# A change to a kernel

A Trainium2 kernel in Tile. Each change is traced through the code before it is run; then its result is given, and at the end why.

## The inputs

From the reference program:

~~~python
kernel_name = 'mk_adaln_attn_ffn_d2_seqx_r4_0cb072'
~~~

The reference program's inputs, by name, type and shape:

~~~text
x: float32 [8, 512, 256]
condB_tauraws: float32 [8]
cond_256: float32 [8, 64]
condB_bn2: float32 [8]
cond_1024: float32 [8, 256]
itok_B_0_7: int32 [8]
itok_B_0_6: int32 [8]
L0_cond_tau_ctx: float32 []
L0_cond_Wg: float32 [256, 512]
L0_cond_bg: float32 [256]
L0_cond_Wn1: float32 [64, 256]
L0_cond_bn1: float32 [64]
L0_cond_Wsoma: float32 [256, 256]
L0_cond_bsoma: float32 [256]
L0_cond_Wtemp: float32 [256, 256]
L0_cond_btemp: float32 [256]
L0_cond_Wout: float32 [256, 256]
L0_cond_gamma: float32 [256]
L0_cond_beta: float32 [256]
L0_attn_W_in: float32 [1024, 256]
L0_attn_conv_w: float32 [512, 1, 4]
L0_attn_conv_b: float32 [512]
L0_attn_W_x: float32 [96, 512]
L0_attn_W_dt: float32 [512, 64]
L0_attn_b_dt: float32 [512]
L0_attn_A_raw: float32 [16, 512]
L0_attn_D: float32 [512]
L0_attn_W_out: float32 [256, 512]
L0_cond2_weight: float32 [8, 256, 256]
L0_cond2_bias: float32 [8, 256]
L0_ffn_Wg: float32 [256, 8]
L0_ffn_bg: float32 [8]
L0_ffn_W1: float32 [8, 256, 512]
L0_ffn_b1: float32 [8, 512]
L0_ffn_W2: float32 [8, 512, 256]
L0_ffn_b2: float32 [8, 256]
L1_cond_wi: float32 [1024, 256]
L1_cond_wo: float32 [256, 1024]
L1_cond_common_wi_a: float32 [16, 256]
L1_cond_common_wi_b: float32 [1024, 16]
L1_cond_common_wo_a: float32 [16, 1024]
L1_cond_common_wo_b: float32 [256, 16]
L1_cond_experts_wi_a: float32 [8, 16, 256]
L1_cond_experts_wi_b: float32 [8, 1024, 16]
L1_cond_experts_wo_a: float32 [8, 16, 1024]
L1_cond_experts_wo_b: float32 [8, 256, 16]
L1_attn_Wq: float32 [512, 256]
L1_attn_Wk: float32 [512, 256]
L1_attn_Wv: float32 [2048, 256]
L1_cond2_down_w: float32 [8, 256, 128]
L1_cond2_down_b: float32 [8, 128]
L1_cond2_up_w: float32 [8, 128, 256]
L1_cond2_up_b: float32 [8, 256]
L1_cond2_ln_g: float32 [8, 256]
L1_cond2_ln_b: float32 [8, 256]
L1_ffn_Wg: float32 [256, 32]
L1_ffn_W1: float32 [32, 256, 128]
L1_ffn_W2: float32 [32, 128, 256]
L1_ffn_W3: float32 [32, 256, 128]
L1_ffn_Ws1: float32 [256, 256]
L1_ffn_Ws2: float32 [256, 256]
L1_ffn_Ws3: float32 [256, 256]
~~~

## The kernel

This version passes the check below. Parts that the changes do not touch are left out, as marked.

~~~python
from contextlib import ExitStack, nullcontext
import numpy as np
import concourse.bass as bass
import concourse.tile as tile
from concourse import mybir
from concourse.masks import make_identity
from concourse._compat import with_exitstack
F32 = mybir.dt.float32
I32 = mybir.dt.int32
AF = mybir.ActivationFunctionType
ALU = mybir.AluOpType
AX = mybir.AxisListType
PSUM = bass.MemoryType.PSUM
P = 128
NB = 8
T = 512
C = 256
KC = C // P
EPS = 1e-5
U32 = mybir.dt.uint32
BF16 = mybir.dt.bfloat16
TS = 256
FAR = float(1 << 20)
E2, K2 = 8, 2
E4, K4, CAP4 = 32, 4, 2048
RW2, RW4 = C + 2 * K2, C + 2 * K4
# ... lines 27 to 33 stand in the diff
    ("tau", 9), ("bn2c", 1), ("fbg", 8), ("bg", 2), ("bsoma", 2), ("btemp", 2), ("gamma", 2),
    ("beta", 2), ("bn1", 1), ("convw", 16), ("convb", 4), ("bdt", 4), ("D", 4), ("A", 64),
    ("blend", 16),
):
    _COLS[_name] = (_n, _n + _w)
    _n += _w
NCOLS = _n
@with_exitstack
def adaln_attn_ffn_kernel(ctx: ExitStack, tc: tile.TileContext, d: dict, out: bass.AP):
    nc = tc.nc
    ts = bass.ts
    const = ctx.enter_context(tc.tile_pool(name="const", bufs=1))
    ident = const.tile([P, P], F32, tag="ident", name="ident")
    make_identity(nc, ident)
    onesdiv = const.tile([P, P], F32, tag="onesdiv", name="onesdiv")
    nc.vector.memset(onesdiv, 1.0 / C)
    one = const.tile([P, 1], F32, tag="one", name="one")
    nc.vector.memset(one, 1.0)
    epst = const.tile([P, 1], F32, tag="epst", name="epst")
    nc.vector.memset(epst, EPS)
    ids = const.tile([1, 2 * NB], I32, tag="ids", name="ids")
    nc.sync.dma_start(ids[:, 0:NB], d["id7"])
    nc.sync.dma_start(ids[:, NB : 2 * NB], d["id6"])
    cols = const.tile([P, NCOLS], F32, tag="cols", name="cols")
    nc.sync.dma_start(cols, d["cols"])
    def col(name, i=0, n=1, p=P):
        a = _COLS[name][0] + i
        return cols[:p, a : a + n]
    def mm(o, pairs):
        for i, (lhsT, rhs) in enumerate(pairs):
            nc.tensor.matmul(o, lhsT, rhs, start=(i == 0), stop=(i == len(pairs) - 1))
    def rep(a, n):
        return a[:, None, :].to_broadcast([a.shape[0], n, a.shape[1]])
    def dynamic(b, which):
        return nc.sync.value_load(ids[0:1, which * NB + b : which * NB + b + 1], min_val=0, max_val=7)
    def layernorm(pool, ps_tile, o, bufs=1):
        mean = ps_tile()
        mm(mean, [(onesdiv, o[:, k, :]) for k in range(KC)])
        cen = pool.tile([P, KC, T], F32, tag="ln_c", name="ln_c", bufs=bufs)
        nc.vector.tensor_tensor(cen, o, rep(mean, KC), ALU.subtract)
        yield 1
        sq = pool.tile([P, KC, T], F32, tag="ln_q", name="ln_q", bufs=bufs)
        nc.gpsimd.tensor_tensor(sq, cen, cen, ALU.mult)
        var = ps_tile()
        mm(var, [(onesdiv, sq[:, k, :]) for k in range(KC)])
        rstd = pool.tile([P, T], F32, tag="ln_r", name="ln_r", bufs=bufs)
        nc.scalar.activation(rstd, var, AF.Sqrt, bias=epst)
        nc.vector.reciprocal(rstd, rstd)
        return cen, rstd
    def softmax(pool, lg, E, scale):
        mx = pool.tile([P, 4], F32, tag="sm_m", name="sm_m")
        nc.vector.tensor_reduce(mx, lg, AX.X, ALU.max)
        pr = pool.tile([P, 4, E], F32, tag="sm_p", name="sm_p")
        nc.vector.tensor_tensor(pr, lg, mx[:, :, None].to_broadcast([P, 4, E]), ALU.subtract)
        nc.scalar.activation(pr, pr, AF.Exp, scale=scale)
        sm = pool.tile([P, 4], F32, tag="sm_s", name="sm_s")
        nc.vector.tensor_reduce(sm, pr, AX.X, ALU.add)
        nc.vector.reciprocal(sm, sm)
        nc.vector.tensor_tensor(pr, pr, sm[:, :, None].to_broadcast([P, 4, E]), ALU.mult)
        return pr
    dram = ctx.enter_context(tc.tile_pool(name="dram", bufs=1, space=bass.MemoryType.DRAM))
# ... lines 95 to 103 left out
    nc.vector.tensor_scalar(later, iota_t, iota_p, -1.0, ALU.is_lt, ALU.mult)
    zeros = dram.tile([P, 16 * (C + 8)], F32, name="zeros", tag="zeros")
    fills = []
    def table(name, n, w, zero=True):
# ... lines 108 to 111 left out
        for i in range(n // (16 * P)):
            fills.append((v[i], zeros[:, 0 : 16 * w]))
        return t
    def last_of(engine):
        return next(i for i in reversed(nc.cur_bb.bb.instructions) if i.engine == engine)
    def filling(pieces):
        first = E2 * len(GROUPS[0]) * T // (16 * P)
        z = const.tile([P, 132], F32, tag="z", name="z")
        nc.vector.memset(z, 0.0)
        nc.sync.dma_start(zeros.rearrange("p (r f) -> p r f", f=132), z[:, None, :].to_broadcast([P, 32, 132]))
        for n, c in enumerate(pieces):
            if fills and n % 4 == 1 and (n > 44 or n < 4 * first):
# ... lines 124 to 129 stand in the diff
            out=table_, out_offset=bass.IndirectOffsetOnAxis(ap=idx, axis=0), in_=src, in_offset=None,
            bounds_check=n - 1, oob_is_err=False,
        )
        if group in members:
            tc.declare_no_dep(i.ins, group=group, reason="unique rows")
# ... lines 135 to 140 stand in the diff
            tc.add_manual_dep(f.ins, m.name, SYNC)
        return f.ins
    def load_after(f, to, src):
        i = nc.sync.dma_start(to, src).ins
        tc.add_manual_dep(i, f.name, SYNC)
        return i
    def behind(ins):
        return tc.issue_after(ins) if ins is not None else nullcontext()
    def interleave(gens, skew):
        gens, active, step = iter(gens), [], 0
        while True:
            g = next(gens, None) if step % skew == 0 else None
            if g is not None:
# ... lines 154 to 156 left out
            for g in list(active):
                c = next(g, None)
                if c is None:
# ... lines 160 to 163 left out
    def Counts(pool, E):
        t = pool.tile([P, NB + 1, E], F32, tag="counts", name="counts")
        nc.vector.memset(t[:, 0, :], 0.0)
        return t
    def dispatch(b, c, ti, dest0, counts, pool, ps_tile, ps_turn, E, K, cap, tab, group):
# ... lines 169 to 178 left out
        with nc.allow_low_precision("zeros and ones"):
            nc.vector.tensor_reduce(sel, oh.rearrange("p a k e -> p a e k"), AX.X, ALU.add)
        for h in range(2):
            pt = ps_turn()
            for a in range(2):
                for k in range(KC):
                    nc.tensor.transpose(pt[:, C * a + P * k : C * a + P * (k + 1)], c[:, k, ts(2 * h + a, P)], ident)
            nc.any.tensor_copy(row[:, 2 * h : 2 * h + 2, 0:C], pt.rearrange("p (a c) -> p a c", a=2))
        yield 2
        pt = ps_tile()
# ... lines 189 to 196 left out
        nc.vector.tensor_tensor(oh, oh, pos[:, :, None, :].to_broadcast([P, 4, K, E]), ALU.mult)
        pk = pool.tile([P, 4, K], F32, tag="pk", name="pk")
        nc.vector.tensor_reduce(pk, oh, AX.X, ALU.add)
        sl = pool.tile([P, 4, K], F32, tag="sl", name="sl")
        nc.vector.tensor_scalar(sl, pk, float(cap), FAR, ALU.is_gt, ALU.mult)
# ... lines 202 to 208 left out
    def schedule(total, pool, ps_tile, E, cap, NT):
# ... lines 210 to 214 left out
        nc.vector.tensor_scalar(edge, iota_e[:, 0 : cap // TS], float(TS), None, ALU.mult)
        nc.vector.tensor_tensor(
            ge, n[:, :, None].to_broadcast([P, E, cap // TS]), edge[:, None, :].to_broadcast([P, E, cap // TS]), ALU.is_gt)
        nc.vector.tensor_reduce(nt, ge, AX.X, ALU.add)
        end = pool.tile([P, E], F32, tag="sc_e", name="sc_e")
        nc.vector.tensor_tensor_scan(end, one.to_broadcast([P, E]), nt, 0.0, ALU.mult, ALU.add)
        start = pool.tile([P, E], F32, tag="sc_s", name="sc_s")
        nc.vector.tensor_tensor(start, end, nt, ALU.subtract)
        te = pool.tile([P, 2], F32, tag="sc_te", name="sc_te")
        nc.vector.tensor_scalar(end, end, iota_p, None, ALU.is_le)
        nc.vector.tensor_reduce(te[:, 0:1], end, AX.X, ALU.add)
        nc.vector.scalar_tensor_tensor(start, start, iota_p, start, ALU.is_le, ALU.mult)
        nc.vector.tensor_reduce(te[:, 1:2], start, AX.X, ALU.max)
        nc.vector.tensor_tensor(te[:, 1:2], iota_p, te[:, 1:2], ALU.subtract)
        nc.vector.scalar_tensor_tensor(te[:, 1:2], te[:, 0:1], float(cap // TS), te[:, 1:2], ALU.mult, ALU.add)
        nc.vector.tensor_scalar(te[:, 1:2], te[:, 1:2], float(E * cap // TS - 1), None, ALU.min)
        dg = pool.tile([P, P], F32, tag="sc_dg", name="sc_dg")
        nc.vector.tensor_scalar(dg, ident, te[:, 0:1], float(C), ALU.mult, ALU.mult)
        pt = ps_tile()
        mm(pt[:, 0:NT], [(onesdiv, dg[:, 0:NT])])
# ... lines 235 to 237 left out
        mm(pr[0:1, 0:NT], [(te[:, 1:2], ident[:, 0:NT])])
        rows = pool.tile([1, 2 * NT], I32, tag="sc_row", name="sc_row")
        nc.vector.tensor_scalar(rows[:, 0:NT], teb[0:1, :], float(E - 1), None, ALU.min)
        nc.vector.tensor_copy(rows[:, NT : 2 * NT], pr[0:1, 0:NT])
        return rows, teb
    def tokens_in(pool, ps_tile, xt, bufs=3):
        pt = ps_tile()
        for k in range(KC):
            for j in range(2):
                nc.tensor.transpose(pt[:, TS * k + P * j : TS * k + P * (j + 1)], xt[:, j, ts(k, P)], ident)
        xT = pool.tile([P, KC, TS], F32, tag="xT", name="xT", bufs=bufs)
        nc.scalar.copy(xT.rearrange("p k t -> p (k t)"), pt)
        return xT
    def tokens_out(pool, xt, ys, te, K, tok, n, group):
        m = pool.tile([P, 2, K], F32, tag="to_m", name="to_m", bufs=3)
        nc.vector.scalar_tensor_tensor(m, xt[:, :, C : C + K], te, xt[:, :, C + K : C + 2 * K], ALU.is_equal, ALU.mult)
        dst = pool.tile([P, 2], F32, tag="to_d", name="to_d", bufs=3)
        nc.vector.tensor_reduce(dst, m, AX.X, ALU.add)
# ... lines 256 to 259 left out
    def gather(r, b, pool, yts, wts, K, tok, f, tags=(("tg", 2), ("tacc", 2))):
        tokv = tok.rearrange("(t p k) c -> t p k c", p=P, k=K)
        for a in range(4):
            g = pool.tile([P, K, C], F32, tag=tags[0][0], name="tg", bufs=tags[0][1])
            load_after(f, g, tokv[4 * r + a])
            acc = pool.tile([P, C], F32, tag=tags[1][0], name="tacc", bufs=tags[1][1])
            nc.scalar.activation(acc, g[:, 0, :], AF.Identity, scale=wts[:, b, a, 0:1])
            for k in range(1, K):
                nc.vector.scalar_tensor_tensor(acc, g[:, k, :], wts[:, b, a, k : k + 1], acc, ALU.mult, ALU.add)
            for k in range(KC):
                nc.tensor.transpose(yts[k][:, ts(a, P)], acc[:, ts(k, P)], ident)
        return yts
    def split3(pool, src, outs, p0, p1):
# ... lines 273 to 281 stand in the diff
    wts4 = const.tile([P, NB, 4, K4], F32, tag="wts4", name="wts4")
    three = const.tile([96, 32], BF16, tag="three", name="three")
    nc.vector.tensor_tensor(three, ident[0:96, 0:32], ident[0:96, 32:64], ALU.add)
    nc.vector.tensor_tensor(three, three, ident[0:96, 64:96], ALU.add)
    def dests(K):
        t = const.tile([P, 4, K], F32, tag=f"dest{K}", name="dest")
        nc.gpsimd.iota(t, pattern=[[P * K, 4], [1, K]], base=-(1 << 20), channel_multiplier=K,
                       allow_small_or_imprecise_dtypes=True)
        return t
    dest2, dest4 = dests(K2), dests(K4)
    xa = [dram.tile([P, KC, T], F32, name=f"xa{b}", tag=f"xa{b}") for b in range(NB)]
    xb = [dram.tile([P, KC, T], F32, name=f"xb{b}", tag=f"xb{b}") for b in range(NB)]
    tab2, tok2 = [], []
    def tables():
        for q, bs in enumerate(GROUPS):
            tab2.append(table(f"tab2_{q}", E2 * len(bs) * T, RW2))
            tok2.append(table(f"tok2_{q}", len(bs) * T * K2, C, zero=False))
        return table("tab4", E4 * CAP4, RW4), table("tok4", NB * T * K4, C)
    done = set()
    def thread_x(wp, wk, ps):
# ... lines 302 to 305 left out
        def gx():
            return ps.tile([P, T], F32, tag="gx", name="gx", bufs=2)
        rows = {}
        def get_row(b):
            t = wk.tile([P, KC, T], F32, tag="x", name="x")
            nc.sync.dma_start(t, d["x"][b])
            rows[b] = t
        get_row(0)
        Wn1 = load("Wn1", [P, KC, 64])
        Wn2 = load("Wn2", [64, 8])
        Wg = load("Wg", [P, 2 * KC, C])
        Wsoma = load("Wsoma", [P, KC, C])
        Wtemp = load("Wtemp", [P, KC, C])
        Wout = load("Wout", [P, KC, C])
        W_in = load("W_in", [P, KC, 1024])
        W_x = load("W_x", [P, 4, 96])
        W_dt = load("W_dt", [64, 512])
        W_out = load("W_out", [P, 4, C])
        alpha = wp.tile([P, 9], F32, tag="alpha", name="alpha")
        nc.scalar.activation(alpha, col("tau", 0, 9), AF.Sigmoid, scale=-1.0)
        A = wp.tile([P, 16, 4], F32, tag="Aexp", name="Aexp")
        nc.scalar.activation(A, col("A", 0, 64).rearrange("p (j n) -> p j n", j=16), AF.Exp)
        nc.vector.tensor_scalar(A, A, -1.0, None, ALU.mult)
        blend = wp.tile([P, KC, 8], F32, tag="blend", name="blend")
        bm = wp.tile([P, KC], F32, tag="bm", name="bm")
        nc.vector.tensor_reduce(bm, col("blend", 0, 16).rearrange("p (k e) -> p k e", k=KC), AX.X, ALU.max)
        nc.vector.tensor_tensor(
            blend, col("blend", 0, 16).rearrange("p (k e) -> p k e", k=KC),
            bm[:, :, None].to_broadcast([P, KC, 8]), ALU.subtract,
        )
        nc.scalar.activation(blend, blend, AF.Exp)
        nc.vector.tensor_reduce(bm, blend, AX.X, ALU.add)
        nc.vector.reciprocal(bm, bm)
        nc.vector.tensor_tensor(blend, blend, bm[:, :, None].to_broadcast([P, KC, 8]), ALU.mult)
        wb = wp.tile([P, 8], F32, tag="wb", name="wb")
        cb = wp.tile([P, 4], F32, tag="cb", name="cb")
        def prepare():
            for k in range(KC):
                nc.vector.tensor_reduce(bm[:, k : k + 1], Wout[:, k, :], AX.X, ALU.add)
                nc.vector.tensor_scalar(bm[:, k : k + 1], bm[:, k : k + 1], 1.0 / C, None, ALU.mult)
                nc.vector.tensor_scalar(Wout[:, k, :], Wout[:, k, :], bm[:, k : k + 1], None, ALU.subtract)
            pt = gx()
            for j in range(8):
                mm(pt[:, j : j + 1], [(W_in[:, k, ts(j, P)], col("beta", k)) for k in range(KC)])
            nc.vector.tensor_copy(wb, pt[:, 0:8])
            for k in range(KC):
                nc.vector.tensor_scalar(W_in[:, k, :], W_in[:, k, :], col("gamma", k), None, ALU.mult)
            for j in range(4):
                nc.vector.scalar_tensor_tensor(
                    cb[:, j : j + 1], wb[:, j : j + 1], col("convw", 4 * j + 3), col("convb", j), ALU.mult, ALU.add)
        xps = []
        for i in range(2):
            t = wp.tile([P, T + 3], F32, tag=f"xp{i}", name=f"xp{i}")
            nc.gpsimd.memset(t[:, 0:3], 0.0)
# ... lines 360 to 399 stand in the diff
                        tr, alpha[:, 1 + i : 2 + i].to_broadcast([P, T]), gm[:, k, :], 0.0, ALU.mult, ALU.add)
                    if i == 0:
                        nc.vector.tensor_scalar(temporal[:, k, :], tr, blend[:, k, 0:1], None, ALU.mult)
# ... lines 403 to 496 stand in the diff
        def states(g):
            return quads[:, g].rearrange("k n c -> k (n c)")
        packs = [dram.tile([4, P, 2, T], F32, name=f"pack{i}", tag=f"pack{i}") for i in range(2)]
        xzs = [dram.tile([P, 4, 2, T], F32, name=f"xzs{i}", tag=f"xzs{i}") for i in range(2)]
        got, B4s = {}, {}
        def get_pack(b, j, k):
            t = wk.tile([P, 2, T], F32, tag="pack", name="packed", bufs=5)
            src = packs[b % 2][j, 32 * k : 32 * k + 32]
            nc.sync.dma_start(t, src[None].to_broadcast([4, 32, 2, T]))
            got[b, j, k] = t
        def get_B4(b, g):
            pt = gx()
            mm(pt, [(states(g), rows[b])])
            t = wk.tile([P, T], F32, tag="B4", name="B4", bufs=4)
            nc.scalar.copy(t, pt)
            B4s[b, g] = t
        fold = wp.tile([P, 32], F32, tag="fold", name="fold")
# ... lines 514 to 607 stand in the diff
        cap = n * T
        def g():
            return ps.tile([P, T], F32, tag="g", name="g", bufs=2)
        def acc():
            return ps.tile([P, T], F32, tag="acc", name="acc", bufs=2)
        with ExitStack() as ph:
            wp = ph.enter_context(tc.tile_pool(name=f"w2_{q}", bufs=1))
            pr2 = ph.enter_context(ExitStack())
            wk = pr2.enter_context(tc.tile_pool(name=f"r2_{q}", bufs=2))
            FC = 4
            fWg = wp.tile([P, KC, E2], F32, tag="fWg", name="fWg")
            nc.sync.dma_start(fWg, d["fWg"])
            counts = Counts(wp, E2)
            def route(r, b):
                x = wk.tile([P, KC, T], F32, tag="x2", name="x2")
                nc.sync.dma_start(x, xa[b])
# ... lines 624 to 626 left out
                cb = wk.tile([P, KC], F32, tag="cb", name="cb")
                nc.sync.dma_start(cb, d["c2b"][bass.ds(s, 1)].rearrange("s p k -> p (s k)"))
                c2 = wk.tile([P, KC, T], F32, tag="c2", name="c2")
                for e in range(KC):
                    pt = g()
                    mm(pt, [(cw[:, k, ts(e, P)], x[:, k, :]) for k in range(KC)])
                    nc.vector.tensor_scalar(c2[:, e, :], pt, cb[:, e : e + 1], None, ALU.add)
# ... lines 634 to 636 left out
                for a in range(4):
                    mm(lp[:, a, :], [(c2[:, k, ts(a, P)], fWg[:, k, :]) for k in range(KC)])
                lg = wk.tile([P, 4, E2], F32, tag="lg", name="lg")
                nc.vector.tensor_tensor(lg, lp, rep(col("fbg", 0, 8), 4), ALU.add)
# ... lines 641 to 651 left out
                nc.vector.tensor_tensor(wts2[:, b], top[:, :, 0:K2], sm[:, :, None].to_broadcast([P, 4, K2]), ALU.mult)
                for _ in dispatch(r, c2, ti, dest2, counts, wk, g, acc, E2, K2, cap, tab, f"tab2_{q}"):
                    yield 4
                yield 4
            for r, b in enumerate(bs):
                yield from route(r, b)
# ... lines 658 to 660 left out
            wk = ph.enter_context(tc.tile_pool(name=f"k2_{q}", bufs=2))
            NT = (n * T * K2 + E2 * (TS - 1)) // TS
            tiles, teb = schedule(counts[:, n, :], wp, g, E2, cap, NT)
            yield 10
            last = []
# ... lines 666 to 699 left out
        with ExitStack() as ph:
            wk = ph.enter_context(tc.tile_pool(name=f"k3_{q}", bufs=1))
            H = 8
# ... lines 703 to 804 left out
    def top4(wp, wk, ps):
# ... lines 806 to 811 left out
        def ps_tile():
            return ps.tile([P, T], F32, tag="gx", name="g4", bufs=2)
        xs = []
        counts = Counts(wp, E4)
        def route(b):
            x = wp.tile([P, KC, T], F32, tag=f"x{b}", name=f"x{b}")
            nc.sync.dma_start(x, xb[b])
            xs.append(x)
# ... lines 820 to 827 left out
            mm(pt, [(dw[:, k, :], x[:, k, :]) for k in range(KC)])
            z = wk.tile([P, T], F32, tag="z", name="z")
            nc.scalar.activation(z, pt, AF.Relu, bias=av[:, 0:1])
            yield 1
            y = wk.tile([P, KC, T], F32, tag="y", name="y4")
            for e in range(KC):
                pt = ps_tile()
                mm(pt, [(uw[:, ts(e, P)], z)])
                nc.vector.scalar_tensor_tensor(y[:, e, :], pt, av[:, 1 + e : 2 + e], x[:, e, :], ALU.add, ALU.add)
            yield 1
            c, rstd = yield from layernorm(wk, ps_tile, y, bufs=2)
            yield 1
            for k in range(KC):
                nc.vector.scalar_tensor_tensor(c[:, k, :], c[:, k, :], av[:, 3 + k : 4 + k], rstd, ALU.mult, ALU.mult)
# ... lines 842 to 845 left out
            for a in range(4):
                mm(lp[:, a, :], [(c[:, k, ts(a, P)], gW[:, k, :]) for k in range(KC)])
# ... lines 848 to 854 left out
            yield from dispatch(b, c, ti, dest4, counts, wk, ps_tile, ps_tile, E4, K4, CAP4, tab4, "tab4")
            yield 1
            yp = [ps.tile([P, T], F32, tag=t, name="y4p") for t in ("yp", "c4")]
            for f in range(KC):
                pa = ps_tile()
                mm(pa, [(sh["Ws1"][:, k, ts(f, P)], c[:, k, :]) for k in range(KC)])
                pb = ps_tile()
                mm(pb, [(sh["Ws3"][:, k, ts(f, P)], c[:, k, :]) for k in range(KC)])
                a = wk.tile([P, T], F32, tag="a", name="a4", bufs=2)
                nc.scalar.activation(a, pa, AF.Silu)
                nc.vector.tensor_tensor(a, a, pb, ALU.mult)
                for k in range(KC):
                    nc.tensor.matmul(yp[k], sh["Ws2"][:, f, ts(k, P)], a, start=(f == 0), stop=(f == KC - 1))
                yield 1
            for k in range(KC):
                nc.vector.tensor_tensor(x[:, k, :], x[:, k, :], yp[k], ALU.add)
        return route, xs, counts
    with ExitStack() as ph:
        pps = ph.enter_context(ExitStack())
        psx = pps.enter_context(tc.tile_pool(name="psx", bufs=1, space=PSUM))
# ... lines 875 to 882 stand in the diff
            while not done.issuperset(bs):
                next(X, 0)
            then = GROUPS[q + 1]
            nx = ny = 0.0
            for c in thread_y(q, bs, psy):
                ny += c
                while not done.issuperset(then) and nx / (len(then) * XROW) < ny / span(bs):
                    nx += next(X, 0)
        for _ in X:
            pass
        assert not fills
        px.close()
        wp = ph.enter_context(tc.tile_pool(name="w4", bufs=1))
        pr4 = ph.enter_context(ExitStack())
        route, xs, counts = top4(wp, pr4.enter_context(tc.tile_pool(name="k4", bufs=2)), psx)
        bs = GROUPS[-1]
        R = interleave((route(b) for b in range(NB - 1)), 5)
        nx = ny = 0.0
        for c in thread_y(len(GROUPS) - 1, bs, psy):
            ny += c
            while nx is not None and nx / ((NB - 1) * P4ROW) < ny / span(bs):
                c = next(R, None)
                nx = None if c is None else nx + c
        for _ in R:
            pass
        for _ in route(NB - 1):
# ... lines 909 to 912 left out
        wk = ph.enter_context(tc.tile_pool(name="t4", bufs=2))
        ps = ph.enter_context(tc.tile_pool(name="ps4", bufs=1, space=PSUM))
        def ps_tile():
            return ps.tile([P, T], F32, tag="g", name="g4", bufs=8)
        NT = (NB * T * K4 + E4 * (TS - 1)) // TS
        rows, teb = schedule(counts[:, NB, :], wp, ps_tile, E4, CAP4, NT)
        last = []
        tab4v = tab4.rearrange("(v p j) f -> v p (j f)", p=P, j=2)
        def expert_tile(i):
            with behind(last[-5] if i > 4 else None):
                te = nc.sync.value_load(rows[0:1, i : i + 1], min_val=0, max_val=E4 - 1)
                v = nc.sync.value_load(rows[0:1, NT + i : NT + i + 1], min_val=0, max_val=E4 * CAP4 // TS - 1)
# ... lines 925 to 927 left out
                last.append(load_after(
# ... lines 929 to 933 left out
            for j in range(2):
                mm(pab[:, ts(j, TS)], [(w[:, TS * j + P * k : TS * j + P * (k + 1)], xT[:, k, :]) for k in range(KC)])
            a = wk.tile([P, TS], F32, tag="ea", name="ea", bufs=3)
            nc.scalar.activation(a, pab[:, 0:TS], AF.Silu)
            nc.vector.tensor_tensor(a, a, pab[:, TS : 2 * TS], ALU.mult)
            yield 1
            py = ps_tile()
            for j in range(2):
                mm(py[:, ts(j, C)], [(a[:, ts(j, P)], w[:, 512:768])])
# ... lines 943 to 945 left out
        for _ in interleave((expert_tile(i) for i in range(NT)), 1):
# ... lines 947 to 962 left out
def _layouts(i):
# ... lines 964 to 967 left out
    rows = lambda v: np.broadcast_to(np.asarray(v).reshape(1, -1), (P, np.asarray(v).size))
    bn1 = np.zeros((P, 1), np.float32)
# ... lines 970 to 1043 left out
~~~

## The check

Each version is built for the chip and then run in the instruction-level simulator with its race detector on. The run must end, and the outputs must be finite and agree with the reference within bounds. A version can fail by a data race, a semaphore race, a deadlock, NaN or inf, wrong values, a read of memory that it has not written, or a refusal by the build. The simulator fills memory that was never written with NaN and refuses most reads of bytes that still belong to an earlier tile. Tile gives a tile its slot at its first write; tiles of one tag take their slots in the order in which the code first writes them, while other ready work may be reordered; a deadlock over slots is found when the kernel is built.

## Change 1, to the kernel above

~~~diff
--- before.py
+++ after.py
@@ -27,7 +27,7 @@
 FW = 1024 + 1024 + C + 4
 GROUPS = [[0], [1, 2], [3, 4, 5], [6, 7]]
 NEX = 4
-XROW, YROW, YGROUP, YTILE, P4ROW = 269.0, 242.0, 20.0, 9.0, 10.0
+XROW, YROW, YGROUP, YTILE, P4ROW = 256.0, 242.0, 20.0, 9.0, 10.0
 _COLS = {}
 _n = 0
 for _name, _w in (
@@ -124,6 +124,18 @@
                 to, src = fills.pop(0)
                 tc.add_manual_dep(nc.sync.dma_start(to, src).ins, last_of(mybir.EngineType.DVE).name, SYNC)
             yield c
+    def in_order(X):
+        last = {}
+        while True:
+            n = len(nc.cur_bb.bb.instructions)
+            c = next(X, None)
+            for i in nc.cur_bb.bb.instructions[n:]:
+                if i.engine in last:
+                    tc.add_manual_dep(i, last[i.engine].name, NOSYNC)
+                last[i.engine] = i
+            if c is None:
+                return
+            yield c
     members = {}
     def scatter(table_, idx, src, n, group):
         i = nc.gpsimd.indirect_dma_start(
@@ -135,6 +147,12 @@
         tc.add_to_no_dep_group(group, i.ins)
         members.setdefault(group, []).append(i.ins)
     SYNC = mybir.DependencyInfo(mybir.DependencyClass.Sync, mybir.DependencyReason.DATA)
+    NOSYNC = mybir.DependencyInfo(mybir.DependencyClass.NoSync, mybir.DependencyReason.DATA)
+    def follow(i, before):
+        tc.add_manual_dep(i.ins, before.name, NOSYNC)
+    def chain(matmuls):
+        for a, b in zip(matmuls, matmuls[1:]):
+            follow(b, a.ins)
     def fence(group):
         f = nc.gpsimd.memset(const.tile([1, 8], F32, tag=f"fence_{group}", name="fence"), 0.0)
         for m in members[group]:
@@ -273,9 +291,13 @@
         r = pool.tile([P, T], F32, tag="tr", name="s3_r", bufs=2)[p0:p1, :]
         m = pool.tile([P, T], BF16, tag="s3_m", name="s3_m")[p0:p1, :]
         nc.scalar.copy(outs[0], src)
+        yield
         nc.vector.tensor_tensor(r, src, outs[0], ALU.subtract)
+        yield
         nc.scalar.copy(m, r)
+        yield
         nc.gpsimd.tensor_tensor(r, r, m, ALU.subtract)
+        yield
         nc.scalar.copy(outs[1], m)
         nc.scalar.copy(outs[2], r)
     wts2 = const.tile([P, NB, 4, K2], F32, tag="wts2", name="wts2")
@@ -360,40 +382,69 @@
             xps.append(t)
         m3 = wp.tile([72, T], BF16, tag="m3", name="m3")
         nc.gpsimd.memset(m3, 0.0)
-        def head_a(b):
+        def head(b):
             x = rows[b]
-            pt = gx()
-            mm(pt[:64, :], [(Wn1[:, k, :], x[:, k, :]) for k in range(KC)])
+            p0 = gx()
+            mm(p0[:64, :], [(Wn1[:, k, :], x[:, k, :]) for k in range(KC)])
+            yield
             h1 = wk.tile([64, T], F32, tag="sg", name="h1", bufs=2)
-            nc.scalar.activation(h1, pt[:64, :], AF.Gelu, bias=col("bn1", p=64))
-            yield 3
-            pt = gx()
-            mm(pt[:8, :], [(Wn2, h1)])
-            m8 = wk.tile([8, T], F32, tag="tr", name="m8", bufs=2)
-            nc.scalar.activation(m8, pt[:8, :], AF.Sigmoid, bias=col("bn2c", p=8))
-            split3(wk, m8, [m3[0:8, :], m3[32:40, :], m3[64:72, :]], 0, 8)
-            yield 4
+            nc.scalar.activation(h1, p0[:64, :], AF.Gelu, bias=col("bn1", p=64))
+            yield
+            p0 = gx()
+            mm(p0[:8, :], [(Wn2, h1)])
+            yield
+            m8 = wk.tile([8, T], F32, tag="dt", name="m8")
+            nc.scalar.activation(m8, p0[:8, :], AF.Sigmoid, bias=col("bn2c", p=8))
+            split = split3(wk, m8, [m3[0:8, :], m3[32:40, :], m3[64:72, :]], 0, 8)
+            next(split)
             ct = wk.tile([P, KC, T], F32, tag="ct", name="ct")
-            for k in range(KC):
+            def context(k):
                 nc.vector.tensor_tensor_scan(
                     ct[:, k, :], alpha[:, 0:1].to_broadcast([P, T]), x[:, k, :], 0.0, ALU.mult, ALU.add)
-                yield 1.3
-            gated = wk.tile([P, KC, T], F32, tag="gated", name="gated")
-            for e in range(KC):
+            context(0)
+            yield
+            next(split)
+            context(1)
+            yield
+            next(split)
+            def gate(e):
                 pt = gx()
                 mm(pt, [(Wg[:, k, ts(e, P)], x[:, k, :]) for k in range(KC)]
                    + [(Wg[:, KC + k, ts(e, P)], ct[:, k, :]) for k in range(KC)])
+                return pt
+            def sigmoid(pt, e, name):
                 sg = wk.tile([P, T], F32, tag="sg", name="sg", bufs=2)
-                nc.scalar.activation(sg, pt, AF.Sigmoid, bias=col("bg", e))
-                nc.gpsimd.tensor_tensor(gated[:, e, :], x[:, e, :], sg, ALU.mult)
-            yield 4
-            temporal = wk.tile([P, KC, T], F32, tag="ct", name="temporal")
-            for i in range(8):
+                nc.scalar.activation(sg, pt, AF.Sigmoid, bias=col(name, e))
+                return sg
+            gated = wk.tile([P, KC, T], F32, tag="gated", name="gated")
+            p0 = gate(0)
+            yield
+            next(split)
+            s0 = sigmoid(p0, 0, "bg")
+            p1 = gate(1)
+            yield
+            next(split, None)
+            nc.gpsimd.tensor_tensor(gated[:, 0, :], x[:, 0, :], s0, ALU.mult)
+            s1 = sigmoid(p1, 1, "bg")
+            yield
+            nc.gpsimd.tensor_tensor(gated[:, 1, :], x[:, 1, :], s1, ALU.mult)
+            def modulation(i):
                 pt = gx()
                 mm(pt, [(three[0:72, i : i + 1].to_broadcast([72, P]), m3)])
+                return pt
+            p0 = modulation(0)
+            yield
+            temporal = wk.tile([P, KC, T], F32, tag="ct", name="temporal")
+            soma = wk.tile([P, KC, T], F32, tag="xc", name="soma")
+            ps_ = {}
+            for i in range(8):
                 gm = wk.tile([P, KC, T], F32, tag="gm", name="gm")
-                nc.vector.scalar_tensor_tensor(gm, rep(pt, KC), 0.5, gated, ALU.add, ALU.mult)
-                yield 1.5
+                nc.vector.scalar_tensor_tensor(gm, rep(p0, KC), 0.5, gated, ALU.add, ALU.mult)
+                if i in (4, 5):
+                    nc.scalar.activation(soma[:, i - 4, :], ps_.pop(i - 4), AF.Gelu, bias=col("bsoma", i - 4))
+                if i < 7:
+                    p0 = modulation(i + 1)
+                yield
                 for k in range(KC):
                     tr = wk.tile([P, T], F32, tag="tr", name="tr", bufs=2)
                     nc.vector.tensor_tensor_scan(
@@ -403,94 +454,149 @@
                     else:
                         nc.vector.scalar_tensor_tensor(
                             temporal[:, k, :], tr, blend[:, k, i : i + 1], temporal[:, k, :], ALU.mult, ALU.add)
-                    yield 2.2
-            soma = wk.tile([P, KC, T], F32, tag="gm", name="soma")
-            for e in range(KC):
+                    if k == 0 and i in (3, 4):
+                        pt = ps_[i - 3] = gx()
+                        mm(pt, [(Wsoma[:, c, ts(i - 3, P)], x[:, c, :]) for c in range(KC)])
+                    if k == 1 and i == 5 and b + 1 < NB:
+                        get_row(b + 1)
+                    yield
+            def project(W, a, e):
                 pt = gx()
-                mm(pt, [(Wsoma[:, k, ts(e, P)], x[:, k, :]) for k in range(KC)])
-                nc.scalar.activation(soma[:, e, :], pt, AF.Gelu, bias=col("bsoma", e))
-            yield 3
-            for e in range(KC):
-                pt = gx()
-                mm(pt, [(Wtemp[:, k, ts(e, P)], temporal[:, k, :]) for k in range(KC)])
-                sg = wk.tile([P, T], F32, tag="sg", name="sg", bufs=2)
-                nc.scalar.activation(sg, pt, AF.Sigmoid, bias=col("btemp", e))
-                nc.gpsimd.tensor_tensor(soma[:, e, :], soma[:, e, :], sg, ALU.mult)
-            yield 3
+                mm(pt, [(W[:, k, ts(e, P)], a[:, k, :]) for k in range(KC)])
+                return pt
+            p0 = project(Wtemp, temporal, 0)
+            yield
+            s0 = sigmoid(p0, 0, "btemp")
+            p1 = project(Wtemp, temporal, 1)
+            yield
+            nc.gpsimd.tensor_tensor(soma[:, 0, :], soma[:, 0, :], s0, ALU.mult)
+            s1 = sigmoid(p1, 1, "btemp")
+            yield
+            nc.gpsimd.tensor_tensor(soma[:, 1, :], soma[:, 1, :], s1, ALU.mult)
+            yield
             cen = wk.tile([P, KC, T], F32, tag="cen", name="cen")
             sq = wk.tile([P, KC, T], F32, tag="gated", name="sq")
-            for e in range(KC):
-                pt = gx()
-                mm(pt, [(Wout[:, k, ts(e, P)], soma[:, k, :]) for k in range(KC)])
-                nc.scalar.copy(cen[:, e, :], pt)
-                nc.scalar.activation(sq[:, e, :], pt, AF.Square)
-                yield 2
-            pt = gx()
-            mm(pt, [(onesdiv, sq[:, k, :]) for k in range(KC)])
+            p0 = project(Wout, soma, 0)
+            yield
+            nc.scalar.copy(cen[:, 0, :], p0)
+            nc.scalar.activation(sq[:, 0, :], p0, AF.Square)
+            p1 = project(Wout, soma, 1)
+            yield
+            nc.scalar.copy(cen[:, 1, :], p1)
+            nc.scalar.activation(sq[:, 1, :], p1, AF.Square)
+            yield
+            p0 = gx()
+            mm(p0, [(onesdiv, sq[:, k, :]) for k in range(KC)])
+            yield
             rstd = wk.tile([P, T], F32, tag="sg", name="rstd", bufs=2)
-            nc.scalar.activation(rstd, pt, AF.Ln, bias=epst)
+            nc.scalar.activation(rstd, p0, AF.Ln, bias=epst)
             nc.scalar.activation(rstd, rstd, AF.Exp, scale=-0.5)
+            yield
             nc.vector.tensor_tensor(cen, cen, rep(rstd, KC), ALU.mult)
-            yield 3
-            rows[b] = cen
-            if b + 1 < NB:
-                get_row(b + 1)
-        def head_b(b):
-            cn = rows[b]
+            yield
             xc = wk.tile([P, 4, T], F32, tag="xc", name="xc")
-            for j in range(4):
-                pt = gx()
-                mm(pt, [(W_in[:, k, ts(j, P)], cn[:, k, :]) for k in range(KC)])
-                xp = xps[j % 2]
-                nc.scalar.activation(xp[:, 3:], pt, AF.Identity, bias=wb[:, j : j + 1])
-                cv = xc[:, j, :]
-                nc.scalar.activation(cv, pt, AF.Identity, scale=col("convw", 4 * j + 3), bias=cb[:, j : j + 1])
+            def taps(pt, j):
+                nc.scalar.activation(xps[j % 2][:, 3:], pt, AF.Identity, bias=wb[:, j : j + 1])
+                nc.scalar.activation(
+                    xc[:, j, :], pt, AF.Identity, scale=col("convw", 4 * j + 3), bias=cb[:, j : j + 1])
+            def conv(j):
                 for i in range(3):
                     nc.vector.scalar_tensor_tensor(
-                        cv, xp[:, i : i + T], col("convw", 4 * j + i), cv, ALU.mult, ALU.add)
-                yield 3
-            nc.scalar.activation(xc, xc, AF.Silu)
-            nc.sync.dma_start(xzs[b % 2][:, :, 0, :], xc)
-            for j in range(4):
-                pt = gx()
-                mm(pt, [(W_in[:, k, ts(4 + j, P)], cn[:, k, :]) for k in range(KC)])
+                        xc[:, j, :], xps[j % 2][:, i : i + T], col("convw", 4 * j + i), xc[:, j, :], ALU.mult, ALU.add)
+            def silu_z(pt, j):
                 sz = wk.tile([P, T], F32, tag="sg", name="sz", bufs=2)
                 nc.scalar.activation(sz, pt, AF.Silu, bias=wb[:, 4 + j : 5 + j])
                 nc.sync.dma_start(xzs[b % 2][:, j, 1, :], sz)
-            yield 5
-            pt = gx()
-            mm(pt[:96, :], [(W_x[:, j, :], xc[:, j, :]) for j in range(4)])
+            pj = [project(W_in, cen, 0)]
+            yield
+            for j in range(4):
+                if j > 0:
+                    conv(j - 1)
+                taps(pj[j], j)
+                pj.append(project(W_in, cen, j + 1))
+                yield
+            conv(3)
+            silu_z(pj[4], 0)
+            pj.append(project(W_in, cen, 5))
+            yield
+            silu_z(pj[5], 1)
+            nc.scalar.activation(xc, xc, AF.Silu)
+            nc.sync.dma_start(xzs[b % 2][:, :, 0, :], xc)
+            pj.append(project(W_in, cen, 6))
+            yield
+            silu_z(pj[6], 2)
+            p0 = gx()
+            mm(p0[:96, :], [(W_x[:, j, :], xc[:, j, :]) for j in range(4)])
+            yield
             dt = wk.tile([64, T], F32, tag="dt", name="dt")
-            nc.scalar.copy(dt, pt[:64, :])
+            nc.scalar.copy(dt, p0[:64, :])
             bc3 = wk.tile([96, T], BF16, tag="bc3", name="bc3", bufs=2)
-            split3(wk, pt[64:96, :], [bc3[64:96, :], bc3[32:64, :], bc3[0:32, :]], 64, 96)
-            yield 3
-            for j2 in range(2):
-                dds, es = [], []
-                for j in (2 * j2, 2 * j2 + 1):
-                    pt = gx()
-                    mm(pt, [(W_dt[:, ts(j, P)], dt)])
-                    dd = wk.tile([P, 2, T], F32, tag=("gated", "ct")[j % 2], name="dd")
-                    e = wk.tile([P, T], F32, tag="sg", name="sp_e", bufs=2)
-                    nc.scalar.activation(e, pt, AF.Abs, bias=col("bdt", j))
-                    nc.vector.tensor_scalar(dd[:, 0, :], pt, col("bdt", j), 0.0, ALU.add, ALU.max)
-                    nc.scalar.activation(e, e, AF.Exp, scale=-1.0)
-                    u = dd[:, 1, :]
-                    nc.vector.tensor_scalar(u, e, 1.0, None, ALU.add)
-                    nc.vector.scalar_tensor_tensor(e, u, 1.0, e, ALU.subtract, ALU.subtract)
-                    dds.append(dd)
-                    es.append(e)
-                yield 3
-                for dd in dds:
-                    nc.scalar.activation(dd[:, 1, :], dd[:, 1, :], AF.Ln)
-                for j, dd, e in zip((2 * j2, 2 * j2 + 1), dds, es):
-                    u = dd[:, 1, :]
-                    nc.gpsimd.tensor_tensor(u, u, e, ALU.subtract)
-                    nc.gpsimd.tensor_tensor(dd[:, 0, :], dd[:, 0, :], u, ALU.add)
-                    nc.gpsimd.tensor_tensor(dd[:, 1, :], dd[:, 0, :], xc[:, j, :], ALU.mult)
-                    nc.sync.dma_start(packs[b % 2][j], dd)
-                yield 3
+            split = split3(wk, p0[64:96, :], [bc3[64:96, :], bc3[32:64, :], bc3[0:32, :]], 64, 96)
+            next(split)
+            pj.append(project(W_in, cen, 7))
+            yield
+            next(split)
+            silu_z(pj[7], 3)
+            dds, es, pd = {}, {}, {}
+            def delta(j):
+                pd[j] = gx()
+                mm(pd[j], [(W_dt[:, ts(j, P)], dt)])
+            def soft1(j):
+                dd = dds[j] = wk.tile([P, 2, T], F32, tag=("gated", "ct")[j % 2], name="dd")
+                e = es[j] = wk.tile([P, T], F32, tag="sg", name="sp_e", bufs=2)
+                nc.scalar.activation(e, pd[j], AF.Abs, bias=col("bdt", j))
+                nc.vector.tensor_scalar(dd[:, 0, :], pd[j], col("bdt", j), 0.0, ALU.add, ALU.max)
+                nc.scalar.activation(e, e, AF.Exp, scale=-1.0)
+            def soft2(j):
+                u, e = dds[j][:, 1, :], es[j]
+                nc.vector.tensor_scalar(u, e, 1.0, None, ALU.add)
+                nc.vector.scalar_tensor_tensor(e, u, 1.0, e, ALU.subtract, ALU.subtract)
+            def soft3(j):
+                nc.scalar.activation(dds[j][:, 1, :], dds[j][:, 1, :], AF.Ln)
+            def soft4(j):
+                dd = dds[j]
+                u = dd[:, 1, :]
+                nc.gpsimd.tensor_tensor(u, u, es[j], ALU.subtract)
+                nc.gpsimd.tensor_tensor(dd[:, 0, :], dd[:, 0, :], u, ALU.add)
+                nc.gpsimd.tensor_tensor(dd[:, 1, :], dd[:, 0, :], xc[:, j, :], ALU.mult)
+                nc.sync.dma_start(packs[b % 2][j], dd)
+            delta(0)
+            yield
+            next(split)
+            soft1(0)
+            delta(1)
+            yield
+            next(split)
+            soft2(0)
+            soft1(1)
+            yield
+            next(split, None)
+            soft2(1)
+            soft3(0)
+            soft3(1)
             rows[b] = bc3
+            yield
+            soft4(0)
+            ready.add(b)
+            yield
+            soft4(1)
+            delta(2)
+            yield
+            delta(3)
+            yield
+            soft1(2)
+            yield
+            soft2(2)
+            soft1(3)
+            yield
+            soft2(3)
+            soft3(2)
+            soft3(3)
+            yield
+            soft4(2)
+            yield
+            soft4(3)
+            yield
         quads = wp.tile([96, 8, 4, 32], BF16, tag="quads", name="quads")
         nc.vector.tensor_copy(
             quads, three.rearrange("k (g n) -> k g n", g=8)[:, :, :, None].to_broadcast([96, 8, 4, 32]))
@@ -514,94 +620,111 @@
         nc.vector.tensor_tensor(fold, ident[:, 0:32], ident[:, 32:64], ALU.add)
         nc.vector.tensor_tensor(fold, fold, ident[:, 64:96], ALU.add)
         nc.vector.tensor_tensor(fold, fold, ident[:, 96:128], ALU.add)
-        def scan(b):
-            bc3 = rows[b]
-            items = [(j, g, k) for j in range(4) for g in range(4) for k in range(4)]
-            yps, Cs, hs, dAs, xz = {}, {}, {}, {}, {}
-            y8 = wk.tile([P, 4, T], F32, tag="y8", name="y8")
-            def begin(i):
-                j, g, k = items[i]
-                t = got[b, j, k]
-                dA = wk.tile([P, T], F32, tag="dA", name="dA", bufs=4)
-                nc.scalar.activation(dA, t[:, 0, :], AF.Exp, scale=A[:, 4 * j + k, g : g + 1])
-                h = wk.tile([P, T], F32, tag="h", name="h", bufs=8)
-                nc.gpsimd.tensor_tensor(h, t[:, 1, :], B4s[b, g], ALU.mult)
-                hs[i], dAs[i] = h, dA
-                if (g, k) == (1, 0):
-                    xz[j] = wk.tile([P, 2, T], F32, tag="xz", name="xz")
-                    nc.sync.dma_start(xz[j], xzs[b % 2][:, j])
-                if j == 0 and g < 3 and k == 1:
-                    get_B4(b, g + 1)
-                if j < 3 and (g, k) == (2, 3):
-                    get_pack(b, j + 1, 0)
-                if j < 3 and g == 3 and k < 3:
-                    get_pack(b, j + 1, k + 1)
-                if j == 3 and b + 1 < NB and g == 3:
-                    if k == 0:
-                        get_pack(b + 1, 0, 0)
-                    if k < 3:
-                        get_pack(b + 1, 0, k + 1)
-                    if k == 3:
-                        get_B4(b + 1, 0)
-            def run(i):
-                j, g, k = items[i]
-                h = hs[i]
+        ready = set()
+        due, product = {}, []
+        items = [(b, j, g, k) for b in range(NB) for j in range(4) for g in range(4) for k in range(4)]
+        yps, Cs, hs, dAs, xz, y8s = {}, {}, {}, {}, {}, {}
+        def begin(n):
+            b, j, g, k = items[n]
+            t = got[b, j, k]
+            dA = wk.tile([P, T], F32, tag="dA", name="dA", bufs=4)
+            nc.scalar.activation(dA, t[:, 0, :], AF.Exp, scale=A[:, 4 * j + k, g : g + 1])
+            h = wk.tile([P, T], F32, tag="h", name="h", bufs=8)
+            nc.gpsimd.tensor_tensor(h, t[:, 1, :], B4s[b, g], ALU.mult)
+            hs[n], dAs[n] = h, dA
+            if (g, k) == (1, 0):
+                xz[b, j] = wk.tile([P, 2, T], F32, tag="xz", name="xz")
+                nc.sync.dma_start(xz[b, j], xzs[b % 2][:, j])
+            if j == 0 and g < 3 and k == 1:
+                get_B4(b, g + 1)
+            if j < 3 and (g, k) == (2, 3):
+                get_pack(b, j + 1, 0)
+            if j < 3 and g == 3 and k < 3:
+                get_pack(b, j + 1, k + 1)
+            if j == 3 and b + 1 < NB and g == 3:
                 if k == 0:
-                    Cs[0] = ps.tile([P, T], F32, tag="c4", name="c4")
-                    mm(Cs[0], [(states(4 + g), bc3)])
-                nc.vector.tensor_tensor_scan(h, dAs.pop(i), h, 0.0, ALU.mult, ALU.add)
-                nc.vector.tensor_tensor(h, h, Cs[0], ALU.mult)
-            def add(i):
-                j, g, k = items[i]
-                if g == 0:
-                    yps[j] = ps.tile([P, T], F32, tag="yp", name="yp")
-                for k in range(4):
-                    nc.tensor.matmul(
-                        yps[j][32 * k : 32 * k + 32, :], fold, hs.pop(i + k), start=(g == 0), stop=(g == 3))
-                if g == 3:
-                    y = wk.tile([P, T], F32, tag="tr", name="y", bufs=2)
-                    nc.vector.scalar_tensor_tensor(y, xz[j][:, 0, :], col("D", j), yps.pop(j), ALU.mult, ALU.add)
-                    nc.gpsimd.tensor_tensor(y8[:, j, :], xz.pop(j)[:, 1, :], y, ALU.mult)
-            begin(0)
-            begin(1)
-            for i in range(64):
-                if i == 58:
-                    yield from after[0]
-                if i < 62:
-                    begin(i + 2)
-                run(i)
-                if i % 4 == 0 and i > 0:
-                    add(i - 4)
-                if i % 2:
-                    yield 5
-            add(60)
-            x = wk.tile([P, KC, T], F32, tag="gm", name="xr")
-            nc.sync.dma_start(x, d["x"][b])
-            for e in range(KC):
-                pt = gx()
-                mm(pt, [(W_out[:, j, ts(e, P)], y8[:, j, :]) for j in range(4)])
+                    get_pack(b + 1, 0, 0)
+                if k < 3:
+                    get_pack(b + 1, 0, k + 1)
+                if k == 3:
+                    get_B4(b + 1, 0)
+        def run(n):
+            b, j, g, k = items[n]
+            h = hs[n]
+            if k == 0:
+                Cs[0] = ps.tile([P, T], F32, tag="c4", name="c4")
+                mm(Cs[0], [(states(4 + g), rows[b])])
+            nc.vector.tensor_tensor_scan(h, dAs.pop(n), h, 0.0, ALU.mult, ALU.add)
+            product[:] = [nc.vector.tensor_tensor(h, h, Cs[0], ALU.mult).ins]
+            if k == 3:
+                due.setdefault(n + 1, []).append(lambda: add(n - 3))
+        def add(n):
+            b, j, g, _ = items[n]
+            if g == 0:
+                yps[0] = ps.tile([P, T], F32, tag="yp", name="yp")
+            chain([nc.tensor.matmul(
+                yps[0][32 * k : 32 * k + 32, :], fold, hs.pop(n + k), start=(g == 0), stop=(g == 3)) for k in range(4)])
+            if g == 3:
+                if j == 0:
+                    y8s[b] = wk.tile([P, 4, T], F32, tag="y8", name="y8")
+                due.setdefault(n + 5, []).append(lambda: gate(b, j, n + 6))
+        def gate(b, j, n):
+            y = wk.tile([P, T], F32, tag="tr", name="y", bufs=2)
+            nc.vector.scalar_tensor_tensor(y, xz[b, j][:, 0, :], col("D", j), yps.pop(0), ALU.mult, ALU.add)
+            due.setdefault(n, []).append(lambda: nc.gpsimd.tensor_tensor(
+                y8s[b][:, j, :], xz.pop((b, j))[:, 1, :], y, ALU.mult))
+            if j == 3:
+                due.setdefault(n + 1, []).append(lambda: finish(b, 0, n + 1))
+        def finish(b, e, n, x=None):
+            if e == 0:
+                x = wk.tile([P, KC, T], F32, tag="cen", name="xr")
+                nc.sync.dma_start(x, d["x"][b])
+            pt = gx()
+            mm(pt, [(W_out[:, j, ts(e, P)], y8s[b][:, j, :]) for j in range(4)])
+            def sum_():
                 nc.vector.tensor_tensor(x[:, e, :], x[:, e, :], pt, ALU.add)
-            nc.sync.dma_start(xa[b], x)
+                if e == 0:
+                    finish(b, 1, n + 1, x)
+                else:
+                    nc.sync.dma_start(xa[b], x)
+                    done.add(b)
+            due.setdefault(n + 1, []).append(sum_)
+        def pieces():
+            for b in range(NB):
+                for i, _ in enumerate(head(b)):
+                    if b == 0 and i == 14:
+                        prepare()
+                    yield
+        H = pieces()
+        while 0 not in ready:
+            next(H)
             yield 3
-        after = [None]
-        for i, c in enumerate(head_a(0)):
-            if i == 14:
-                prepare()
-            yield c
-        yield from head_b(0)
         for k in range(4):
             get_pack(0, 0, k)
         get_B4(0, 0)
-        def head(b):
-            yield from head_a(b)
-            yield from head_b(b)
-        for b in range(NB):
-            after[0] = head(b + 1) if b + 1 < NB else iter(())
-            for c in scan(b):
-                c += next(after[0], 0)
-                c += next(after[0], 0)
-                yield c
-            done.add(b)
+        begin(0)
+        begin(1)
+        N = len(items)
+        for n in range(N):
+            b, i = divmod(n, 64)
+            if i == 58 and b + 1 < NB:
+                while b + 1 not in ready:
+                    next(H)
+                    yield 0
+            if n + 2 < N:
+                begin(n + 2)
+            run(n)
+            for f in due.pop(n, ()):
+                f()
+            next(H, None)
+            if i % 12 == 4:
+                next(H, None)
+            yield 4
+        while due:
+            n = min(due)
+            for f in due.pop(n):
+                f()
+            yield 4
     def thread_y(q, bs, ps):
         n = len(bs)
         tab, tok = tab2[q], tok2[q]
@@ -875,8 +998,8 @@
         psy = pps.enter_context(tc.tile_pool(name="psy", bufs=1, space=PSUM))
         px = ph.enter_context(ExitStack())
         tab4, tok4 = tables()
-        X = filling(thread_x(
-            px.enter_context(tc.tile_pool(name="wx", bufs=1)), px.enter_context(tc.tile_pool(name="kx", bufs=1)), psx))
+        X = filling(in_order(thread_x(
+            px.enter_context(tc.tile_pool(name="wx", bufs=1)), px.enter_context(tc.tile_pool(name="kx", bufs=1)), psx)))
         def span(bs):
             return len(bs) * YROW + YGROUP + (len(bs) * T * K2 + E2 * (TS - 1)) // TS * YTILE
         for q, bs in enumerate(GROUPS[:-1]):
~~~

### Trace

1. Hunks in order.
- `XROW` 269 to 256: pacing constant only.
- `in_order`: a NoSync edge from each instruction of `thread_x` to the previous one on its engine.
- `NOSYNC`, `follow`, `chain`: edges between the four `fold` matmuls.
- `split3` becomes a generator of five segments (tags `tr` bufs 2, `s3_m`).
- `head` merges `head_a` and `head_b`: `m8` moves to tag `dt`, `soma` to `xc`; the `gx` tiles (PSUM, bufs 2) are held across yields; `get_row(b + 1)` moves up; `ready.add(b)` comes after `soft4(0)`.
- The scan becomes one loop over 512 items with a `due` table; `xr` moves to tag `cen`; one head piece per item, two when `i % 12 == 4`.
- `X` is wrapped in `in_order`.

2. With written order now forced per engine, a deadlock arises wherever a tile needs a slot and every holder has a reader written later on the waiting engine or waiting for work ordered there. Head pieces, numbered by yield: 0-8 start, 9+3i to 11+3i modulation trip i (9-32), 33-36 Wtemp, 37-42 layernorm, 43 first `W_in`, 44-47 taps, 48, 49, 50 (`W_x`), 51 (`dt`), 52 `delta(0)`, 53, 54, 55 (`rows[b] = bc3`), 56 (`ready.add`), 57-64. Each head has 65 pieces.

3. Pacing. The prologue runs pieces 0-56 of head 0. Row 0 calls `next(H)` 64 times plus extras at i = 4, 16, 28, 40, 52: 69 per row. Before iteration i the count is i plus the extras so far. Items 0-6 give 8 calls (i=4 doubles), pieces 57-64 of head 0. Call m (1-based) in row 0 runs head 1 piece m-9. Before i=58 there are 63 calls, so pieces up to 54; the `while` runs 55 and 56. Items 58-63 run 57-62. Row 1 then begins with pieces 63, 64 of head 1, and call m runs head 2 piece m-3. Before i=58, 63 calls reach piece 60, past ready; the end of row 1 (69 calls) reaches piece 66, which is head 3 piece 1. Row 2: call m runs head 3 piece m+1; 69 calls end at piece 70, head 4 piece 5. The head gains 4 pieces per row. Row r≥2 starts at piece 4r-6 of head r+1.

4. Does the drift break `rows`, `packs` or `xzs`? Head r+2 in row r reaches at most piece 4(r+1)-7, for r=5 piece 17. It touches neither `xzs` nor `packs` there. `get_row(b+1)` at piece 26 of head b writes `rows[b+1]`; `x = rows[b]` is read at piece 0 of the next head, after it. In row r, head r+1 writes `xzs[(r+1)%2]` from piece 48 and `packs` from 56: the other parity from row r. Row r-1's last `xz` load is at its item 50, earlier. `bc3` has bufs 2, holding rows r and r+1. Closed.

5. Are packs written before they are fetched? Row 0: `get_pack(0,0,k)` follows `soft4(0)`; pack 1 is fetched in `begin(11)` at i=9, and `soft4(1)` ran at i=0; `soft4(3)` at i=6 precedes item 43. `get_pack(b+1,0,0)` is in `begin` of item 60, at i=58, after the `ready` loop. `get_B4(b+1,0)` reads `rows[b+1]`, set to `bc3` at piece 55. Ordered by data.

6. PSUM `gx`, two slots, three users in the scan loop: head, `get_B4`, `finish`. `get_B4` is read at once. `finish` holds its tile across an iteration. Timing for row b, j=3: `add` with n = 60 is due at item 64 (run(63) sets n+1); `gate` due at 60+5 = 65; `gate(b,3,66)` sets the product at 66 and `finish(b,0,67)` at 67; `sum_` at 68 calls `finish(b,1,68)`, whose `sum_` is put in `due[69]`. In next-row terms: F0 written i=3, read i=4; F1 written i=4, read i=5. `get_B4` for g+1 happens in `begin` of items 1, 5, 9, at i=-1, 3, 7. A new tile needs a free slot, so at most one other tile with a later-written reader may be live.

7. Row 1, i=3: `begin(5)` B4 (head holds piece 0 tile from call 3 at i=2: one live, fits). `finish` writes F0: live are head `p0` and F0, two. Call 4, piece 1 reads `p0`. i=4: `sum_` reads F0, F1 written. Calls 5, 6: piece 2 writes `p0` (live F1, p0), piece 3 reads. i=5 frees F1. Fits.
Row 2: calls 4,5,6 are pieces 5, 6, 7. Piece 5 writes gate 0 (live F0, g0). i=4: F0 read, F1 written. Piece 6 reads g0 then writes g1; piece 7 reads g1. Fits.
Row 3, pieces m+5: i=2 piece 8 writes modulation 0; i=3 B4 passes, F0, piece 9 reads and writes modulation 1 (live F0, mod1). i=4 F1; pieces 10, 11 allocate none. i=5 frees; piece 12. Fits.
Row 4, m+9: pieces 13, 14, 15 with one modulation tile live plus F. Fits.
Row 5, m+13: i=3 piece 17; i=4 F1 live with mod3; piece 18 reads mod3, writes mod4; piece 19 is i=3, k=0: `pt = ps_[i - 3] = gx()`. Live then: F1 (read at item 5 by `sum_` on VectorE), mod4 (read at piece 21). The soma tile is third. It waits for F1's release: `sum_` on VectorE, written after piece 19's vector work. `sum_` needs only F1's matmul (earlier on TensorE) and earlier VectorE work: `run(5)`, with k=1, has no matmul; its `h` and `dA` need no TensorE work behind the stalled matmul. So the slot frees. Step 6's rule was too strict: the cycle needs a TensorE dependency.

8. Row 5 further: mod4 and soma0 both live from piece 19 to 21. Call 7 (i=5) piece 20, call 8 (i=6) piece 21. B4 at i=7 comes later. Piece 22 (i=7, after B4) writes soma1 beside mod5; read at piece 24 (i=9). No `gx` user between. Fits.

9. Row 6, m+17: row starts at piece 18 (i=0), 19 (i=1), 20 (i=2). At i=3, before piece 21, `begin(5)` calls `get_B4`, whose matmul needs `gx` while mod4 and soma0 are live. Their readers are in piece 21: `gm` on VectorE and the Gelu on ScalarE. The Gelu is behind B4's `nc.scalar.copy(t, pt)`, so only mod4 can free. `gm` sits behind `run(3)` and, in `due` at i=3, `finish` (DMA and matmul only). `run(3)` has k=3, no matmul; `h`, `dA` for item 3 came from `begin(3)`. `gm` needs the `gm` slot and `gated`, both free of later work. So mod4 frees, B4 runs, its copy frees the slot, F0 takes it. Then piece 21: the Gelu frees soma0, mod5 takes that. i=4: `run(4)` matmul, `sum_`, F1. Piece 22 writes soma1 with F1, mod5 live; `sum_` at i=5 frees F1 without TensorE. Escapes, provided a freed slot of either position may be taken.

10. Does `xr` on tag `cen` (one slot) collide? Written i=3, read to i=5; the head's `cen` lives pieces 38-51. In row r≤6 the head is at most near piece 23; row 7 has no head (row 6 finishes head 7 at call 47). Closed.

11. `yp`, one slot: `gate` is due at n+5, the next `add` with g=0 at n+8. `xz`, one slot: loaded at `begin` of item 4 of the next j (iteration n+6 relative: n=12, load at 18); the product reading old `xz` is due at 18, written after `begin`. The load waits on SP; GpSimd's `h` in `begin(20)` uses packs fetched earlier. No cycle. `y8`: new at item 16, old read by item 4. `m8` on `dt`: last read piece 4; `dt` read until piece 58. `soma` last read piece 38, `xc` first written 44, last read piece 64. `sg`: `silu_z` tiles drain by DMA.

12. `done.add(b)` follows the `xa[b]` store; the tail `while due` completes row 7. `fills` count depends on lines left out; pieces number over 570.

13. No certain fault found. The riskiest access is `get_B4` in row 6 with both `gx` slots held; the `gm` line releases one without TensorE. A build deadlock is possible if slots rotate strictly. Forecast: pass.

Verdict before the run: it passes the check (chance of passing: 62 in 100).

### Result

The version deadlocked.

~~~text
DeadlockException: Deadlock detected!
Tile h_9032 (needed by I-9033, InstTensorTensor from kernel.py::633) is waiting for a slot of tag 'h' (without tag= or offset=, a tile's tag is its name) of pool 'kx' (bufs=8); all of that tag's slots are held by h_8809, h_8822, h_8872, h_8890, h_8901, h_8945, h_8975, h_9004.
Tile gx_8963 (needed by I-8964, InstMatmult from kernel.py::64) is waiting for a slot of tag 'gx' (without tag= or offset=, a tile's tag is its name) of pool 'psx' (bufs=2); all of that tag's slots are held by gx_8911, gx_8955.
If the tiles on a line above must be live at the same time, raise bufs= for their tag or give some of them another tag.
  line 1163, in kernel: nc, arrays = build(_layouts(inputs))
  line 1158, in build: with tile.TileContext(nc) as tc:
~~~

## Trying a fix

`gx_8963` has no slot: `gx_8911` and `gx_8955` hold both; `h_9032` waits behind. Each head has 64 pieces, not 65, so row 5 starts at piece 19. At i=2 piece 21 writes modulation 5 (`gx_8911`); at i=3 `finish` takes `gx_8955`, then piece 22 projects soma 1 (`gx_8963`). Both readers follow `run(4)` on VectorE, whose `c4` matmul is ordered behind soma 1 by `in_order`. The early `ps_[i - 3] = gx()` sets this off. It recurs unprinted: at i=63 `get_B4(6, 1)` would meet modulation 5 and soma 1 unread. Head pieces beside `finish` or `get_B4` must keep one unread tile. Projecting soma after `gm` reads its modulation, with Gelu at once, cures both; mending `finish` alone would leave `get_B4`.

~~~diff
--- before.py
+++ after.py
@@ -437,10 +437,11 @@
             temporal = wk.tile([P, KC, T], F32, tag="ct", name="temporal")
             soma = wk.tile([P, KC, T], F32, tag="xc", name="soma")
-            ps_ = {}
             for i in range(8):
                 gm = wk.tile([P, KC, T], F32, tag="gm", name="gm")
                 nc.vector.scalar_tensor_tensor(gm, rep(p0, KC), 0.5, gated, ALU.add, ALU.mult)
                 if i in (4, 5):
-                    nc.scalar.activation(soma[:, i - 4, :], ps_.pop(i - 4), AF.Gelu, bias=col("bsoma", i - 4))
+                    pt = gx()
+                    mm(pt, [(Wsoma[:, c, ts(i - 4, P)], x[:, c, :]) for c in range(KC)])
+                    nc.scalar.activation(soma[:, i - 4, :], pt, AF.Gelu, bias=col("bsoma", i - 4))
                 if i < 7:
                     p0 = modulation(i + 1)
@@ -455,7 +456,4 @@
                         nc.vector.scalar_tensor_tensor(
                             temporal[:, k, :], tr, blend[:, k, i : i + 1], temporal[:, k, :], ALU.mult, ALU.add)
-                    if k == 0 and i in (3, 4):
-                        pt = ps_[i - 3] = gx()
-                        mm(pt, [(Wsoma[:, c, ts(i - 3, P)], x[:, c, :]) for c in range(KC)])
                     if k == 1 and i == 5 and b + 1 < NB:
                         get_row(b + 1)
~~~

After the patch soma reuses a slot whose modulation `gm` has already read, so one head tile stays beside `finish` or `get_B4`. The other pairs, pieces 51 to 52 and 58 to 59, miss the iterations with those users in every row. `x` is still read at piece 24, before `get_row(b + 1)` at piece 26. Piece counts and memory stay the same. The remaining risk is a race or a left-out line that the deadlock hid; passing is likelier. Chance of passing: 80 in 100.

The patched version passed the check.

The pass confirms that the patched version builds, gets past the `gx` deadlock and agrees with the reference; it was not run on a chip. The second meeting, at i=63, was reasoned and never run alone. The patch cures the fault, giving up the pieces between each Wsoma product and its Gelu. "`x` is still read at piece 24": that read is new, the last was at piece 22. `finish` still holds its tile across `run`, so it depends on alignment. "must keep one unread tile" is stricter than needed: before the patch, in row 4 at i=4, soma 0 is written while modulation 4 and the tile of `finish` are unread, and `sum_` at i=5 frees a slot without waiting for the stalled matmul.

## Why change 1 failed

The rule comes from the code and the message: a tile waits for a slot until one holder's reads and writes have all run, so under forced per-engine order at least one holder must have no read or write that waits, directly or through another engine, for work ordered behind the stalled instruction.

Before the change two things protected these lines: the head and the scan's last sums read their `gx` tiles before the next yield, and without `in_order` other ready work could be issued ahead of the waiting matmul.

On a chip. The build stops while the instructions are being ordered, so no program exists and nothing reaches a chip.

The trace in hindsight. Step 2 miscounted: "57-64. Each head has 65 pieces." The yields after `ready.add(b)` close pieces 56 to 63, so each head has 64. Step 3's "gains 4 pieces per row" should be 5: for rows 1 to 6, call m of row r runs piece m+5r-7 of head r+1, that is m-2, m+3, m+8, m+13, m+18 and m+23.

Steps 7 to 9 therefore gave the rows wrong alignments. "Row 5, m+13" is really row 4, and "Row 6, m+17" never occurs. The offset m+18 was never visited, neither at its start nor at i=63, although step 7 had the right test, "the cycle needs a TensorE dependency". A recount of the printed yields would have led there.

Step 10's "call 47" should be call 40, and its "near piece 23" should be pieces 27 to 30 (items 3 to 5 of row 6); its conclusion stands, since `cen` is first written at piece 38. The same miscount moves other numbers without changing their conclusions: step 3's row 0 "m-9" is m-8, step 4's "piece 17" is piece 23 (the bound is 5r-2), step 5's `soft4(3)` runs at i=5, and step 11's "piece 64" is piece 63. Step 13's "if slots rotate strictly" was not needed, since neither slot can be freed, and its riskiest access, the `get_B4` of step 9, rests on the offset that never occurs.

To carry over. When generators are interleaved at a drifting rate under forced per-engine order, count the yields exactly and test every row's offset. Wherever a tag's live tiles exceed `bufs`, check that at least one holder's reads and writes can all run without work ordered behind the stalled instruction; if every holder has one that needs such work, the build deadlocks.
